# A change to a kernel

A Trainium2 kernel in Tile. Each change is traced through the code before it is run; then its result is given, and at the end why.

## The kernel

This version passes the check below.

~~~python
from contextlib import ExitStack
import concourse.bass as bass
import concourse.tile as tile
from concourse import mybir
from concourse.bass import ts
from concourse.masks import make_identity
from concourse._compat import with_exitstack
FP = mybir.dt.float32
I32 = mybir.dt.int32
AF = mybir.ActivationFunctionType
ALU = mybir.AluOpType
AX = mybir.AxisListType
PSUM = bass.MemoryType.PSUM
P = 128
EPS = 1e-5
L2_EPS = 1e-12
HEADS = 16
SCALE = 16.0
ROOT_SCALE = 4.0
FAR = -3.0e38
@with_exitstack
def tile_adaln_attention_moe(
    ctx: ExitStack,
    tc: tile.TileContext,
    x: bass.AP,
    g_norm: bass.AP,
    wq: bass.AP,
    wkv: bass.AP,
    wout: bass.AP,
    g_out: bass.AP,
    router: bass.AP,
    w1: bass.AP,
    w2: bass.AP,
    cT: bass.AP,
    wmod: bass.AP,
    out: bass.AP,
):
    nc = tc.nc
    B, N, D = x.shape
    DC = D // P
    T = B * N
    NT = T // P
    TPB = N // P
    HID = wq.shape[1]
    DH = HID // HEADS
    QB = 512
    QT = QB // P
    NBLK = T // QB
    NJ = N // P
    PAIR = 2
    E = router.shape[1]
    I2 = w1.shape[2]
    I = I2 // 2
    FC = E * I // P
    IR = I - P
    TOP = 2
    SETS = ((0, (NBLK - 1) * QT), ((NBLK - 1) * QT, NT))
    def tiles_for(n):
        return (TOP * n * P + E * (P - 1)) // P
    NM = [tiles_for(t1 - t0) for t0, t1 in SETS]
    MOST = max(t1 - t0 for t0, t1 in SETS)
    xt = x.rearrange("b (t p) d -> p (b t) d", p=P)
    ot = out.rearrange("b (t p) d -> p (b t) d", p=P)
    const = ctx.enter_context(tc.tile_pool(name="const", bufs=1))
    keep = ctx.enter_context(tc.tile_pool(name="keep", bufs=1))
    xs = keep.tile([P, NT, D], FP, name="xs")
    WEIGHT, TO, BATCH, ROW = D, D + 1, D + 2, D + 4
    rows = keep.tile([P, NT, ROW], FP, name="rows")
    hT = rows[:, :, :D].rearrange("p t (c q) -> p t c q", q=P)
    chosen = keep.tile([P, NT, TOP, E], FP, name="chosen")
    share = keep.tile([P, NT], FP, name="share")
    place = keep.tile([P, NT, TOP], FP, name="place")
    place_i = keep.tile([P, NT, TOP], I32, name="place_i")
    second_to = keep.tile([P, NT], I32, name="second_to")
    at_w1 = [keep.tile([P, n], I32, name=f"at_w1_{i}") for i, n in enumerate(NM)]
    at_w2 = [keep.tile([P, n], I32, name=f"at_w2_{i}") for i, n in enumerate(NM)]
    wkv_sb = const.tile([P, DC, 2 * DH], FP, name="wkv_sb")
    wq_sb = const.tile([P, DC, HID], FP, tag="wq", name="wq_sb")
    wout_sb = const.tile([P, HEADS, D], FP, name="wout_sb")
    rt_sb = const.tile([P, DC, E], FP, name="rt_sb")
    cT_sb = const.tile([P, DC, B], FP, name="cT_sb")
    gn_col = const.tile([P, DC], FP, name="gn_col")
    wmod_sb = keep.tile([P, DC, 6 * D], FP, tag="w1", name="wmod_sb")
    wmod_in = wmod.rearrange("(c p) n -> p c n", p=P)
    wq_in = wq.rearrange("(c p) n -> p c n", p=P)
    nc.sync.dma_start(out=cT_sb, in_=cT.rearrange("(c p) b -> p c b", p=P))
    for t in range(PAIR):
        nc.sync.dma_start(out=xs[:, t, :], in_=xt[:, t, :])
    nc.sync.dma_start(out=wmod_sb[:, :, : 2 * D], in_=wmod_in[:, :, : 2 * D])
    for t in range(PAIR, QT):
        nc.sync.dma_start(out=xs[:, t, :], in_=xt[:, t, :])
    nc.sync.dma_start(out=gn_col, in_=g_norm.rearrange("(c p) -> p c", p=P))
    nc.sync.dma_start(out=wkv_sb, in_=wkv.rearrange("(c p) n -> p c n", p=P))
    nc.sync.dma_start(out=wq_sb[:, :, :QB], in_=wq_in[:, :, :QB])
    for t in range(QT, TPB):
        nc.sync.dma_start(out=xs[:, t, :], in_=xt[:, t, :])
    nc.sync.dma_start(out=wq_sb[:, :, QB:], in_=wq_in[:, :, QB:])
    nc.sync.dma_start(out=wmod_sb[:, :, 2 * D :], in_=wmod_in[:, :, 2 * D :])
    nc.sync.dma_start(out=xs[:, TPB:, :], in_=xt[:, TPB:, :])
    nc.sync.dma_start(out=wout_sb, in_=wout.rearrange("(h p) n -> p h n", p=P))
    nc.sync.dma_start(out=rt_sb, in_=router.rearrange("(c p) e -> p c e", p=P))
    ident = const.tile([P, P], FP, name="ident")
    make_identity(nc, ident)
    ones = const.tile([P, P], FP, name="ones")
    nc.vector.memset(ones, 1.0)
    before = const.tile([P, P], FP, name="before")
    nc.gpsimd.affine_select(
        before, ones, [[1, P]], ALU.is_gt, 0.0, base=0, channel_multiplier=-1
    )
    counts = const.tile([P, NM[0]], FP, name="counts")
    for m in range(NM[0]):
        nc.vector.memset(counts[:, m : m + 1], float(m))
    minus_half = const.tile([P, QT], FP, name="minus_half")
    nc.vector.memset(minus_half, -0.5)
    for i, (t0, t1) in enumerate(SETS):
        first_to = rows[:, t0:t1, TO].bitcast(I32)
        nc.gpsimd.iota(
            second_to[:, t0:t1], [[TOP * P, t1 - t0]], base=0, channel_multiplier=TOP
        )
        nc.vector.tensor_copy(first_to, second_to[:, t0:t1])
        nc.vector.tensor_scalar(second_to[:, t0:t1], second_to[:, t0:t1], 1, None, ALU.add)
    for b in range(B):
        nc.vector.memset(rows[:, b * TPB : (b + 1) * TPB, BATCH:], float(b))
    empty_to = const.tile([P, len(SETS)], I32, name="empty_to")
    for i, (t0, t1) in enumerate(SETS):
        nc.gpsimd.iota(
            empty_to[:, i : i + 1], [[0, 1]], base=TOP * (t1 - t0) * P, channel_multiplier=1
        )
    rank = const.tile([P, E], FP, name="rank")
    for e in range(E):
        nc.vector.memset(rank[:, e : e + 1], float(E - e))
    one_ca = const.tile([P, B, D], FP, name="one_ca")
    sa = const.tile([P, B, D], FP, name="sa")
    gg = const.tile([P, B, D], FP, name="gg")
    gb = const.tile([P, B, D], FP, name="gb")
    one_cb = const.tile([P, D], FP, name="one_cb")
    sb = const.tile([P, D], FP, name="sb")
    def rsqrt(out, src, scale, add):
        nc.gpsimd.tensor_scalar(out, src, scale, add, ALU.mult, ALU.add)
        nc.gpsimd.tensor_tensor(out, out, minus_half[:, : out.shape[1]], ALU.pow)
    def statistics(pool, rows, n, name):
        mv = pool.tile([P, QT, 2], FP, tag="mv", name=f"mv_{name}")[:, :n, :]
        for i, row in enumerate(rows):
            st = pool.tile([P, 6], FP, tag="st", name=f"st_{name}_{i}")
            nc.vector.bn_stats(st, row)
            nc.vector.bn_aggr(mv[:, i, :], st)
        rs = pool.tile([P, QT], FP, tag="rs", name=f"rs_{name}")[:, :n]
        rsqrt(rs, mv[:, :, 1], 1.0, EPS)
        return mv, rs
    dram = ctx.enter_context(tc.tile_pool(name="dram", bufs=1, space=bass.MemoryType.DRAM))
    sorted_x = [dram.tile([n * P, ROW], FP, name=f"sorted_x{i}") for i, n in enumerate(NM)]
    results = [
        dram.tile([(TOP * (t1 - t0) + 1) * P, D], FP, name=f"results{i}")
        for i, (t0, t1) in enumerate(SETS)
    ]
    EARLY = 3
    mx = ctx.enter_context(tc.tile_pool(name="mx", bufs=1))
    with ExitStack() as attn:
        big = attn.enter_context(tc.tile_pool(name="big", bufs=1))
        work = attn.enter_context(tc.tile_pool(name="work", bufs=2))
        small = attn.enter_context(tc.tile_pool(name="small", bufs=4))
        ps_s = attn.enter_context(tc.tile_pool(name="ps_s", bufs=3, space=PSUM))
        ps_o = attn.enter_context(tc.tile_pool(name="ps_o", bufs=2, space=PSUM))
        ps_m = attn.enter_context(tc.tile_pool(name="ps_m", bufs=3, space=PSUM))
        gout_bc = work.tile([P, QT, D], FP, tag="proj", name="gout_bc", bufs=1)[:, 0, :]
        nc.sync.dma_start(out=gout_bc, in_=g_out.partition_broadcast(P))
        sc = small.tile([P, DC, B], FP, tag="sc", name="sc", bufs=1)
        nc.scalar.activation(sc, cT_sb, AF.Silu)
        scb = work.tile([P, DC, B, P], FP, tag="scb", name="scb", bufs=1)
        nc.vector.tensor_copy(scb, sc.unsqueeze(3).to_broadcast([P, DC, B, P]))
        def mod_row(b, lo, n, name):
            ps = ps_m.tile([P, 2 * D], FP, tag="mm", name=f"{name}_{b}")
            for c in range(DC):
                nc.tensor.matmul(
                    ps[:, :n],
                    scb[:, c, b, :],
                    wmod_sb[:, c, lo : lo + n],
                    start=(c == 0),
                    stop=(c == DC - 1),
                )
            return ps
        def modulate_in(b):
            ps = mod_row(b, 0, 2 * D, "s_c")
            nc.vector.tensor_scalar(one_ca[:, b, :], ps[:, D:], 1.0, None, ALU.add)
            nc.scalar.copy(sa[:, b, :], ps[:, :D])
        def gate(dst, b, lo, name):
            ps = mod_row(b, lo, D, name)
            g = work.tile([P, D], FP, tag="h", name=f"g_{name}{b}")
            nc.vector.tensor_copy(g, ps[:, :D])
            mag = work.tile([P, D], FP, tag="z", name=f"mag_{name}{b}")
            nc.vector.scalar_tensor_tensor(mag, g, -1.0, g, ALU.mult, ALU.max)
            nc.vector.tensor_scalar(mag, mag, 0.25, None, ALU.max)
            nc.vector.tensor_scalar(g, g, 0.0, 2.0, ALU.is_ge, ALU.mult)
            nc.vector.scalar_tensor_tensor(dst, g, -1.0, mag, ALU.add, ALU.mult)
        def gate_a(b):
            gate(gg[:, b, :], b, 2 * D, "ga")
            nc.vector.tensor_tensor(gg[:, b, :], gg[:, b, :], gout_bc, ALU.mult)
        def gate_b(b):
            gate(gb[:, b, :], b, 5 * D, "gb")
        def modulate_moe(b):
            ps = mod_row(b, 3 * D, 2 * D, "s_b")
            nc.vector.tensor_scalar(one_cb, ps[:, D:], 1.0, None, ALU.add)
            nc.scalar.copy(sb, ps[:, :D])
        def clear_sorted():
            for i, (n, to) in enumerate(zip(NM, sorted_x)):
                zero = work.tile([P, ROW], FP, tag="h", name=f"zero_{i}")
                nc.vector.memset(zero, 0.0)
                nc.vector.tensor_copy(zero[:, TO : TO + 1].bitcast(I32), empty_to[:, i : i + 1])
                nc.sync.dma_start(
                    out=to.rearrange("(m p) d -> p m d", p=P),
                    in_=zero.unsqueeze(1).to_broadcast([P, n, ROW]),
                )
        w1_at = []
        def load_w1():
            w1_sb = keep.tile([P, E, DC, I2], FP, tag="w1", name="w1_sb")
            w1_in = w1.rearrange("(c p) e i -> p e c i", p=P)
            for c in range(DC):
                nc.sync.dma_start(out=w1_sb[:, :, c, :], in_=w1_in[:, :, c, :])
            w1_at.append(w1_sb)
        def load_w2():
            w2s = const.tile([P, E, 2, D], FP, tag="wq", name="w2s")
            w2_in = w2.rearrange("(e i) n -> i e n", i=I)
            nc.gpsimd.memset(w2s[:, :, 1, :], 0.0)
            nc.sync.dma_start(out=w2s[:, :, 0, :], in_=w2_in[:P])
            nc.sync.dma_start(out=w2s[:IR, :, 1, :], in_=w2_in[P:])
            w1_at.append(w2s)
        kT = big.tile([P, T], FP, name="kT")
        vs = big.tile([P, NT, DH], FP, name="vs")
        def normalised(src, n, scale, name):
            sq = work.tile([P, n, DH], FP, tag="sq", name=f"sq_{name}", bufs=1)
            rn = small.tile([P, n], FP, tag="rn", name=f"rn_{name}")
            nc.scalar.activation(sq, src, AF.Square)
            nc.vector.tensor_reduce(rn, sq, AX.X, ALU.add)
            rsqrt(rn, rn, 1.0 / ROOT_SCALE**2, L2_EPS / (scale * ROOT_SCALE) ** 2)
            vn = work.tile([P, n, DH], FP, tag=f"vn{n}", name=f"vn_{name}")
            nc.vector.tensor_tensor(
                vn, src, rn.unsqueeze(2).to_broadcast([P, n, DH]), ALU.mult
            )
            return vn
        z_of, kn_of = {}, {}
        def norm_in(t, h, mv, rs, i):
            b = t // TPB
            nc.vector.scalar_tensor_tensor(
                h, xs[:, t, :], mv[:, i, 0:1], one_ca[:, b, :], ALU.subtract, ALU.mult
            )
            nc.vector.scalar_tensor_tensor(
                h, h, rs[:, i : i + 1], sa[:, b, :], ALU.mult, ALU.add
            )
        def norm_again(t, h, mv, rs, i):
            z = work.tile([P, D], FP, tag="z", name=f"z_{t}")
            nc.vector.tensor_scalar(
                z, h, mv[:, i, 0:1], rs[:, i : i + 1], ALU.subtract, ALU.mult
            )
            z_of[t] = z
        def key_value(t, pool, tag):
            z = z_of.pop(t)
            tp = ps_m.tile([P, DC, P], FP, tag="mm", name=f"tp_{t}")
            for c in range(DC):
                nc.tensor.transpose(tp[:, c, :], z[:, ts(c, P)], ident)
            for c in range(DC):
                nc.scalar.activation(
                    hT[:, t, c, :], tp[:, c, :], AF.Copy, scale=gn_col[:, c : c + 1]
                )
            kv = pool.tile([P, 2, DH], FP, tag=tag, name=f"kv_{t}")
            for c in range(DC):
                nc.tensor.matmul(
                    kv.rearrange("p a d -> p (a d)"),
                    hT[:, t, c, :],
                    wkv_sb[:, c, :],
                    start=(c == 0),
                    stop=(c == DC - 1),
                )
            nc.scalar.copy(vs[:, t, :], kv[:, 1, :])
            return kv
        def normalised_keys(tiles, kvs):
            rn = small.tile([P, QT], FP, tag="rn", name=f"rnk_{tiles[0]}")[:, : len(tiles)]
            for i, kv in enumerate(kvs):
                sq = work.tile([P, HG, DH], FP, tag="sq", name=f"sqk_{tiles[i]}", bufs=1)
                nc.scalar.activation(sq[:, 0, :], kv[:, 0, :], AF.Square, accum_out=rn[:, i : i + 1])
            rsqrt(rn, rn, 1.0 / ROOT_SCALE**2, L2_EPS / ROOT_SCALE**2)
            for i, kv in enumerate(kvs):
                kn = work.tile([P, DH], FP, tag="vn1", name=f"vnk_{tiles[i]}")
                nc.vector.tensor_scalar(kn, kv[:, 0, :], rn[:, i : i + 1], None, ALU.mult)
                kn_of[tiles[i]] = kn
        def prep_norm(t):
            mv, rs = statistics(small, [xs[:, t, :]], 1, f"p{t}")
            h = work.tile([P, D], FP, tag="h", name=f"h_{t}")
            norm_in(t, h, mv, rs, 0)
            mv, rs = statistics(small, [h], 1, f"n{t}")
            norm_again(t, h, mv, rs, 0)
        def prep_kv(t):
            normalised_keys([t], [key_value(t, ps_m, "mm")])
        def prep_key(t):
            kp = ps_m.tile([P, P], FP, tag="mm", name=f"kp_{t}")
            nc.tensor.transpose(kp, kn_of.pop(t), ident)
            nc.scalar.copy(kT[:, ts(t, P)], kp)
        HG = QB // DH
        NG = HEADS // HG
        CW = P // HG
        class Queries:
            def __init__(self, blk):
                self.blk = blk
                self.groups = []
                self.units = [(g, i) for g in range(NG) for i in range(QT)]
                self.made = []
            def make(self, pool=ps_m, tag="mm"):
                g, i = self.units.pop(0)
                q = pool.tile([P, HG, DH], FP, tag=tag, name=f"q_{self.blk}_{i}_{g}")
                for c in range(DC):
                    nc.tensor.matmul(
                        q.rearrange("p h d -> p (h d)"),
                        hT[:, self.blk * QT + i, c, :],
                        wq_sb[:, c, ts(g, QB)],
                        start=(c == 0),
                        stop=(c == DC - 1),
                    )
                self.made.append((g, i, normalised(q, HG, SCALE, f"q{self.blk}_{i}_{g}")))
            def turn(self, only_act=False):
                g, i, qn = self.made.pop(0)
                tp = ps_m.tile([P, HG, P], FP, tag="mm", name=f"qp_{self.blk}_{i}_{g}")
                for j in range(HG):
                    nc.tensor.transpose(tp[:, j, :], qn[:, j, :], ident)
                if i == 0:
                    self.groups.append(
                        big.tile([P, HG, QB], FP, tag="qT", name=f"qT_{self.blk}_{g}", bufs=NG + 1)
                    )
                dst = self.groups[g][:, :, ts(i, P)]
                if i % 2 and not only_act:
                    nc.vector.tensor_copy(dst, tp)
                else:
                    nc.scalar.copy(dst, tp)
            def head(self, h):
                return self.groups[h // HG][:, h % HG, :]
        def attention(blk, q, steps, besides):
            b = blk * QB // N
            sums, outs, probs = {}, {}, {}
            left = {h: NJ for h in range(HEADS)}
            def score(h, j):
                s = ps_s.tile([P, QB], FP, tag="s", name=f"s_{blk}_{h}_{j}")
                nc.tensor.matmul(
                    s, kT[:, ts(b * NJ + j, P)], q.head(h), start=True, stop=True
                )
                p = work.tile([P, QB], FP, tag="p", name=f"p_{blk}_{h}_{j}", bufs=4)
                nc.scalar.activation(p, s, AF.Exp)
                probs[h, j] = p
            def gather(h, j):
                p = probs.pop((h, j))
                if j == 0:
                    outs[h] = ps_o.tile([P, QB], FP, tag="o", name=f"o_{blk}_{h}")
                    sums[h] = work.tile(
                        [P, QB], FP, tag="sum", name=f"sum_{blk}_{h}", bufs=HG + 1
                    )
                    probs[h] = p
                nc.tensor.matmul(
                    outs[h], vs[:, b * NJ + j, :], p, start=(j == 0), stop=(j == NJ - 1)
                )
                if j:
                    first = probs.pop(h) if j == 1 else sums[h]
                    nc.vector.tensor_tensor(sums[h], first, p, ALU.add)
                if j == NJ - 1:
                    nc.scalar.copy(q.head(h), outs.pop(h))
            def close(h0):
                den = ps_m.tile([P, QB], FP, tag="mm", name=f"den_{blk}_{h0}")
                for i in range(HG):
                    nc.tensor.matmul(
                        den[i * CW : (i + 1) * CW, :],
                        ones[:, :CW],
                        sums.pop(h0 + i),
                        start=True,
                        stop=True,
                    )
                rden = work.tile([P, QB], FP, tag="rden", name=f"rden_{blk}_{h0}", bufs=1)
                nc.vector.reciprocal(rden, den)
                spread = dram.tile([HG, QB], FP, tag="rden", name=f"spread_{blk}_{h0}", bufs=2)
                nc.sync.dma_start(out=spread, in_=rden[::CW, :])
                for i in range(HG):
                    wide = work.tile(
                        [P, QB], FP, tag="wide", name=f"wide_{blk}_{h0 + i}", bufs=HG
                    )
                    nc.sync.dma_start(out=wide, in_=spread[i, :].partition_broadcast(P))
                    nc.vector.tensor_tensor(
                        q.head(h0 + i), q.head(h0 + i), wide, ALU.mult
                    )
            AHEAD = 2
            for s in steps[:AHEAD]:
                score(*s)
            for n, (h, j) in enumerate(steps):
                for f in besides.pop(n, ()):
                    f()
                if n + AHEAD < len(steps):
                    score(*steps[n + AHEAD])
                gather(h, j)
                if j == 2 and h and h % HG == 0:
                    close(h - HG)
            assert not besides
            return lambda: close(HEADS - HG)
        def project(blk, q, last):
            o = work.tile([P, QT, D], FP, tag="proj", name=f"proj_{blk}", bufs=1)
            def heads(ps, i, lo, hi):
                for h in range(lo, hi):
                    nc.tensor.matmul(
                        ps,
                        q.head(h)[:, ts(i, P)],
                        wout_sb[:, h, :],
                        start=(h == 0),
                        stop=(h == HEADS - 1),
                    )
            first = HEADS - HG
            ps = [ps_m.tile([P, D], FP, tag="mm", name=f"pr_{blk}_{i}") for i in range(2)]
            heads(ps[0], 0, 0, 3)
            last()
            heads(ps[0], 0, 3, first)
            heads(ps[1], 1, 0, first)
            for i in range(2):
                heads(ps[i], i, first, HEADS)
                nc.scalar.copy(o[:, i, :], ps[i])
            for i in range(2, QT):
                ps = ps_m.tile([P, D], FP, tag="mm", name=f"pr_{blk}_{i}")
                heads(ps, i, 0, HEADS)
                nc.scalar.copy(o[:, i, :], ps)
            return o
        class Settle:
            def __init__(self, blk, o):
                self.blk, self.o = blk, o
                self.ls = keep.tile([P, QT, E], FP, tag="ls", name=f"ls_{blk}")
                self.pools(work, small, ps_m, "mm")
            def pools(self, wide, small, psum, tag):
                self.wide, self.small, self.psum, self.tag = wide, small, psum, tag
            def of_outputs(self):
                o = self.o
                self.mv, self.rs = statistics(
                    small, [o[:, i, :] for i in range(QT)], QT, f"o{self.blk}"
                )
            def residual(self, i0, i1):
                blk, o = self.blk, self.o
                b = blk * QB // N
                t0 = blk * QT
                for i in range(i0, i1):
                    nc.vector.tensor_scalar(
                        o[:, i, :], o[:, i, :], self.mv[:, i, 0:1], self.rs[:, i : i + 1],
                        ALU.subtract, ALU.mult,
                    )
                    nc.vector.tensor_tensor(o[:, i, :], o[:, i, :], gg[:, b, :], ALU.mult)
                at = xs[:, t0 + i0 : t0 + i1, :]
                nc.vector.tensor_tensor(at, at, o[:, i0:i1, :], ALU.add)
            def norms(self):
                blk = self.blk
                self.mv, self.rs = statistics(
                    self.small, [xs[:, blk * QT + i, :] for i in range(QT)], QT, f"x{blk}"
                )
            def logits(self, i):
                t = self.blk * QT + i
                row = rows[:, t, :D]
                nc.vector.scalar_tensor_tensor(
                    row, xs[:, t, :], self.mv[:, i, 0:1], one_cb, ALU.subtract, ALU.mult
                )
                nc.vector.scalar_tensor_tensor(
                    row, row, self.rs[:, i : i + 1], sb, ALU.mult, ALU.add
                )
                tp = self.psum.tile([P, DC, P], FP, tag=self.tag, name=f"tp2_{t}")
                for c in range(DC):
                    nc.tensor.transpose(tp[:, c, :], row[:, ts(c, P)], ident)
                rT = self.wide.tile([P, DC, P], FP, tag="h", name=f"rT_{t}")
                nc.scalar.copy(rT, tp)
                lg = self.psum.tile([P, E], FP, tag=self.tag, name=f"lg_{t}")
                for c in range(DC):
                    nc.tensor.matmul(
                        lg, rT[:, c, :], rt_sb[:, c, :], start=(c == 0), stop=(c == DC - 1)
                    )
                nc.vector.tensor_copy(self.ls[:, i, :], lg)
            def weights(self):
                blk, ls = self.blk, self.ls
                t0 = blk * QT
                def wide(a):
                    return a.unsqueeze(2).to_broadcast([P, QT, E])
                def largest(k):
                    m = self.small.tile([P, QT], FP, tag="m", name=f"m_{blk}_{k}")
                    at = chosen[:, t0 : t0 + QT, k, :]
                    nc.vector.tensor_reduce(m, ls, AX.X, ALU.max)
                    nc.vector.tensor_tensor(at, ls, wide(m), ALU.is_equal)
                    nc.vector.tensor_tensor(
                        at, at, rank.unsqueeze(1).to_broadcast([P, QT, E]), ALU.mult
                    )
                    r = self.small.tile([P, QT], FP, tag="r", name=f"r_{blk}_{k}")
                    nc.vector.tensor_reduce(r, at, AX.X, ALU.max)
                    nc.vector.tensor_tensor(at, at, wide(r), ALU.is_equal)
                    return m, at
                m1, at1 = largest(0)
                nc.vector.scalar_tensor_tensor(ls, at1, FAR, ls, ALU.mult, ALU.add)
                m2, at2 = largest(1)
                p1, e2 = rows[:, t0 : t0 + QT, WEIGHT], share[:, t0 : t0 + QT]
                nc.vector.tensor_tensor(e2, m2, m1, ALU.subtract)
                nc.scalar.activation(e2, e2, AF.Exp)
                nc.vector.tensor_scalar(p1, e2, 1.0, None, ALU.add)
                nc.vector.reciprocal(p1, p1)
                nc.vector.tensor_tensor(e2, e2, p1, ALU.mult)
        filled = [keep.tile([P, E], FP, name=f"filled_{i}") for i in range(len(SETS))]
        for f in filled:
            nc.vector.memset(f, 0.0)
        end = keep.tile([P, E], FP, name="end")
        filled_in = filled
        def count(blk, filled, work, psum, tag):
            t0 = blk * QT
            n = QT * TOP
            pairs = chosen[:, t0 : t0 + QT].rearrange("p t k e -> p (t k) e")
            ps = psum.tile([P, 2, n, E], FP, tag=tag, name=f"count_{blk}")
            for i, m in enumerate((before, ones)):
                nc.tensor.matmul(
                    ps[:, i].rearrange("p n e -> p (n e)"),
                    m,
                    pairs.rearrange("p n e -> p (n e)"),
                    start=True,
                    stop=True,
                )
            own = work.tile([P, n, E], FP, tag="z", name=f"own_{blk}")
            for i in range(n):
                nc.vector.tensor_tensor(own[:, i], ps[:, 0, i], filled, ALU.add)
                nc.vector.tensor_tensor(filled, filled, ps[:, 1, i], ALU.add)
            nc.vector.tensor_tensor(own, own, pairs, ALU.mult)
            nc.vector.tensor_reduce(
                place[:, t0 : t0 + QT].rearrange("p t k -> p (t k)"), own, AX.X, ALU.add
            )
        def bases(i, work):
            t0, t1 = SETS[i]
            filled = filled_in[i]
            over = work.tile([P, E, MOST], FP, tag="z", name=f"over_{i}")
            nc.vector.tensor_scalar(
                over, counts[:, :MOST].unsqueeze(1).to_broadcast([P, E, MOST]), float(P), None, ALU.mult
            )
            nc.vector.tensor_tensor(
                over, filled.unsqueeze(2).to_broadcast([P, E, MOST]), over, ALU.is_gt
            )
            nc.vector.tensor_reduce(filled, over, AX.X, ALU.add)
            nc.vector.tensor_copy(end[:, 0:1], filled[:, 0:1])
            for e in range(1, E):
                nc.vector.tensor_tensor(
                    end[:, e : e + 1], end[:, e - 1 : e], filled[:, e : e + 1], ALU.add
                )
            nc.vector.tensor_tensor(filled, end, filled, ALU.subtract)
            nc.vector.tensor_scalar(filled, filled, float(P), None, ALU.mult)
            n = (t1 - t0) * TOP
            base = work.tile([P, n, E], FP, tag="h", name=f"base_{i}")
            nc.vector.tensor_tensor(
                base,
                chosen[:, t0:t1].rearrange("p t k e -> p (t k) e"),
                filled.unsqueeze(1).to_broadcast([P, n, E]),
                ALU.mult,
            )
            first = work.tile([P, n], FP, tag="z", name=f"first_{i}")
            nc.vector.tensor_reduce(first, base, AX.X, ALU.add)
            nc.vector.tensor_tensor(
                place_i[:, t0:t1].rearrange("p t k -> p (t k)"),
                place[:, t0:t1].rearrange("p t k -> p (t k)"),
                first,
                ALU.add,
            )
            n = NM[i]
            past = work.tile([P, n, E], FP, tag="h", name=f"past_{i}")
            nc.vector.tensor_tensor(
                past,
                counts[:, :n].unsqueeze(2).to_broadcast([P, n, E]),
                end.unsqueeze(1).to_broadcast([P, n, E]),
                ALU.is_ge,
            )
            owner = work.tile([P, n], FP, tag="z", name=f"owner_{i}")
            nc.vector.tensor_reduce(owner, past, AX.X, ALU.add)
            nc.vector.tensor_scalar(owner, owner, float(E - 1), None, ALU.min)
            nc.vector.tensor_scalar(at_w1[i], owner, float(DC * I2), None, ALU.mult)
            nc.vector.tensor_scalar(at_w2[i], owner, float(2 * D), None, ALU.mult)
        def scatter(to, i, t):
            nc.gpsimd.indirect_dma_start(
                out=sorted_x[i],
                out_offset=bass.IndirectOffsetOnAxis(ap=to, axis=0),
                in_=rows[:, t, :],
                in_offset=None,
            )
        def scatter_some(k, t, n):
            to = work.tile([P, HG, DH], I32, tag="sq", name=f"to_{k}_{t}", bufs=1)[:, 0, :n]
            nc.vector.tensor_copy(to, place_i[:, t : t + n, k])
            for i in range(n):
                scatter(to[:, i : i + 1], 0, t + i)
        def choose_second(t0, t1):
            nc.gpsimd.tensor_copy(rows[:, t0:t1, WEIGHT], share[:, t0:t1])
            nc.gpsimd.tensor_copy(rows[:, t0:t1, TO].bitcast(I32), second_to[:, t0:t1])
        def warm(n, name):
            ps = ps_m.tile([P, QB], FP, tag="mm", name=f"warm_{name}")
            for _ in range(n):
                nc.tensor.matmul(
                    ps.rearrange("p (a b) -> p a b", b=P),
                    ones,
                    ones.unsqueeze(1).to_broadcast([P, QB // P, P]),
                    start=True,
                    stop=True,
                )
        q = Queries(0)
        pairs = [list(range(t, t + PAIR)) for t in range(0, QT, PAIR)]
        first = [statistics(small, [xs[:, t, :] for t in ts2], PAIR, f"p{ts2[0]}") for ts2 in pairs]
        warm(3, "a")
        modulate_in(0)
        warm(5, "b")
        second, hs = [], {}
        for ts2, (mv, rs) in zip(pairs, first):
            both = work.tile([P, QB], FP, tag="p", name=f"h_{ts2[0]}", bufs=4)
            for i, t in enumerate(ts2):
                hs[t] = both[:, ts(i, D)]
                norm_in(t, hs[t], mv, rs, i)
            second.append(statistics(small, [hs[t] for t in ts2], PAIR, f"n{ts2[0]}"))
        for n, (ts2, (mv, rs)) in enumerate(zip(pairs, second)):
            for i, t in enumerate(ts2):
                norm_again(t, hs[t], mv, rs, i)
            normalised_keys(ts2, [key_value(t, ps_o, "o") for t in ts2])
            for t in ts2:
                q.make(ps_s, "s")
            if n:
                for t in ts2:
                    q.turn(True)
            for t in ts2:
                prep_key(t)
        for t in ts2:
            q.turn(True)
        HALF = NJ // 2
        settle = None
        for blk in range(NBLK):
            steps = [(h, j) for h in range(HEADS) for j in range(NJ)]
            if blk == 0:
                steps[: 2 * NJ] = [
                    (h, j + k) for k in (0, HALF) for h in range(2) for j in range(HALF)
                ]
            besides = {n: [] for n in range(len(steps))}
            def at(h, j, f, *a):
                besides[h * NJ + j].append(lambda: f(*a))
            after = Queries(blk + 1) if blk + 1 < NBLK else None
            for h in range(HEADS):
                src = q if h < HEADS - HG else after
                if src is not None:
                    at(h, 0, src.make)
                    at(h, 4, src.turn)
            if settle is not None:
                for i in range(QT):
                    at(1 + i, 2, settle.logits, i)
                at(1 + QT, 2, settle.weights)
                at(1 + QT, 4, count, blk - 1, filled[0], work, ps_m, "mm")
            if blk == 0:
                for i, t in enumerate(range(QT, TPB)):
                    at(0, i, prep_norm, t)
                    at(0, i + 1, prep_kv, t)
                    at(0, i + 2, prep_key, t)
                for b in range(B):
                    at(2 + b, 3, gate_a, b)
                    at(2 + b, 6, gate_b, b)
                at(5, 3, modulate_moe, 0)
                at(5, 6, modulate_in, 1)
            if blk == 1:
                at(9, 0, clear_sorted)
            if blk == N // QB:
                at(QT + 3, 2, modulate_moe, 1)
                at(9, 0, load_w1)
            if blk == NBLK - 1:
                at(QT + 2, 2, bases, 0, work)
                times = [(k, t) for k in range(TOP) for t in range(0, SETS[0][1], 3)]
                for n, (k, t) in enumerate(times):
                    if k and not t:
                        at(QT + 3 + n, 2, choose_second, *SETS[0])
                    at(QT + 3 + n, 3, scatter_some, k, t, 3)
                at(HEADS - HG + 1, 0, load_w2)
            for t in range(TPB, NT):
                h = 8 + t - TPB
                if blk == 0:
                    at(h, 1, prep_norm, t)
                    at(h, 3, prep_kv, t)
                    at(h, 6, prep_key, t)
            last = attention(blk, q, steps, besides)
            settle = Settle(blk, project(blk, q, last))
            settle.of_outputs()
            if after is not None:
                settle.residual(0, QT)
                settle.norms()
            q = after
        w1_sb, w2s = w1_at
    with ExitStack() as moe:
        mg = moe.enter_context(tc.tile_pool(name="mg", bufs=3))
        ms = moe.enter_context(tc.tile_pool(name="ms", bufs=2))
        my = moe.enter_context(tc.tile_pool(name="my", bufs=4))
        ps_u = moe.enter_context(tc.tile_pool(name="ps_u", bufs=3, space=PSUM))
        ps_t = moe.enter_context(tc.tile_pool(name="ps_t", bufs=3, space=PSUM))
        ps_y = moe.enter_context(tc.tile_pool(name="ps_y", bufs=2, space=PSUM))
        TURNS = 3
        acts = [mg.tile([P, 2 * P], FP, name=f"sact_{i}", bufs=1) for i in range(TURNS)]
        for a in acts:
            nc.gpsimd.memset(a[:, I:], 0.0)
        w1_flat = w1_sb.rearrange("p e c i -> p (e c i)")
        w2_flat = w2s.rearrange("p e c d -> p (e c d)")
        last = (E - 1) * DC * I2
        RING = 12
        PRE = 7
        FETCH = sum(NM) - 1 - PRE
        def row_buffer(name):
            return mg.tile([P, TOP * D], FP, tag="x", name=name, bufs=RING)
        class Sorted:
            def __init__(self, i, m):
                self.i, self.at = i, m
                self.m = m + sum(NM[:i])
                if self.m < EARLY:
                    self.x = mx.tile([P, ROW], FP, name=f"x_{self.m}")
                else:
                    self.x = row_buffer(f"x_{self.m}")[:, :ROW]
                nc.sync.dma_start(out=self.x, in_=sorted_x[i][ts(m, P), :])
            def turn(self):
                m = self.m
                tp = ps_t.tile([P, DC, P], FP, tag="t", name=f"xp_{m}")
                for c in range(DC):
                    nc.tensor.transpose(tp[:, c, :], self.x[:, ts(c, P)], ident)
                self.xT = mg.tile([P, DC, P], FP, tag="xT", name=f"xT_{m}")
                nc.scalar.copy(self.xT, tp)
            def up(self):
                m = self.m
                at = nc.values_load(
                    at_w1[self.i][0:1, self.at : self.at + 1],
                    engines=[mybir.EngineType.PE],
                    min_val=0,
                    max_val=last,
                    skip_runtime_bounds_check_because="the expert's number is clamped",
                )
                u = ps_u.tile([P, I2], FP, tag="u", name=f"su_{m}")
                for c in range(DC):
                    nc.tensor.matmul(
                        u,
                        self.xT[:, c, :],
                        w1_flat[:, c * I2 :][:, bass.ds(at, I2)],
                        start=(c == 0),
                        stop=(c == DC - 1),
                    )
                g = mg.tile([P, I], FP, tag="g", name=f"sg_{m}")
                nc.scalar.activation(g, u[:, :I], AF.Silu)
                self.act = acts[m % TURNS]
                nc.vector.tensor_tensor(self.act[:, :I], g, u[:, I:], ALU.mult)
            def turn_back(self):
                m = self.m
                tp = ps_t.tile([P, 2, P], FP, tag="t", name=f"ap_{m}")
                for c in range(2):
                    nc.tensor.transpose(tp[:, c, :], self.act[:, ts(c, P)], ident)
                self.actT = mg.tile([P, 2, P], FP, tag="sactT", name=f"sactT_{m}")
                nc.scalar.copy(self.actT, tp)
            def down(self):
                m = self.m
                at = nc.values_load(
                    at_w2[self.i][0:1, self.at : self.at + 1],
                    engines=[mybir.EngineType.PE],
                    min_val=0,
                    max_val=(E - 1) * 2 * D,
                    skip_runtime_bounds_check_because="the expert's number is clamped",
                )
                y = ps_y.tile([P, D], FP, tag="y", name=f"sy_{m}")
                for c in range(2):
                    nc.tensor.matmul(
                        y,
                        self.actT[:, c, :],
                        w2_flat[:, c * D :][:, bass.ds(at, D)],
                        start=(c == 0),
                        stop=(c == 1),
                    )
                ysb = mg.tile([P, D], FP, tag="ysb", name=f"ysb_{m}", bufs=4)
                nc.vector.scalar_tensor_tensor(
                    ysb, y, self.x[:, WEIGHT : WEIGHT + 1], self.gate, ALU.mult, ALU.mult
                )
                nc.gpsimd.indirect_dma_start(
                    out=results[self.i],
                    out_offset=bass.IndirectOffsetOnAxis(
                        ap=self.x[:, TO : TO + 1].bitcast(I32), axis=0
                    ),
                    in_=ysb,
                    in_offset=None,
                )
            def gates(self):
                if self.i:
                    self.gate = gb[:, B - 1, :]
                    return
                self.gate = mg.tile([P, D], FP, tag="gate", name=f"gate_{self.m}")
                nc.vector.scalar_tensor_tensor(
                    self.gate, gb_more, self.x[:, BATCH : BATCH + 1], gb[:, 0, :],
                    ALU.mult, ALU.add,
                )
        def fetch(t):
            i = 0 if t < SETS[0][1] else 1
            at = t - SETS[i][0]
            y = row_buffer(f"y_{t}").rearrange("p (k d) -> p k d", k=TOP)
            nc.sync.dma_start(
                out=y,
                in_=results[i][TOP * at * P : TOP * (at + 1) * P, :].rearrange(
                    "(p k) d -> p k d", k=TOP
                ),
            )
            return y
        def combine(t, y):
            res = my.tile([P, D], FP, tag="res", name=f"res_{t}")
            nc.vector.tensor_tensor(res, y[:, 0, :], y[:, 1, :], ALU.add)
            nc.vector.tensor_tensor(res, res, xs[:, t, :], ALU.add)
            nc.sync.dma_start(out=ot[:, t, :], in_=res)
        settle.pools(mg, ms, ps_t, "t")
        gb_more = mg.tile([P, D], FP, name="gb_more", bufs=1)
        nc.vector.tensor_tensor(gb_more, gb[:, 1, :], gb[:, 0, :], ALU.subtract)
        which = [(i, m) for i, n in enumerate(NM) for m in range(n)]
        tiles = []
        fetched = []
        LAG = 4
        for m in range(len(which) + LAG):
            while len(tiles) < min(m + 1 + PRE, len(which)):
                tiles.append(Sorted(*which[len(tiles)]))
            if m < len(tiles):
                tiles[m].turn()
            if 0 <= m - 1 < len(tiles):
                tiles[m - 1].up()
            if 0 <= m - 3 < len(tiles):
                tiles[m - 3].gates()
                tiles[m - 3].turn_back()
            if 0 <= m - LAG < len(tiles):
                tiles[m - LAG].down()
            if m < QT:
                settle.residual(m, m + 1)
            elif m == QT:
                settle.norms()
            elif QT < m <= 2 * QT:
                settle.logits(m - QT - 1)
            elif m == 2 * QT + 1:
                settle.weights()
            elif m == 2 * QT + 2:
                count(NBLK - 1, filled[1], mg, ps_t, "t")
            elif m == 2 * QT + 3:
                bases(1, mg)
                for k in range(TOP):
                    if k:
                        choose_second(*SETS[1])
                    for t in range(*SETS[1]):
                        scatter(place_i[:, t, k : k + 1], 1, t)
            t = m - FETCH
            if 0 <= t < SETS[0][1]:
                fetched.append((t, fetch(t)))
            if t >= 2 and fetched:
                combine(*fetched.pop(0))
        while fetched:
            combine(*fetched.pop(0))
        for t in range(*SETS[1]):
            fetched.append((t, fetch(t)))
        while fetched:
            combine(*fetched.pop(0))
_OUT = ((2, 1024, 256), "float32")
def kernel(**inputs):
    import numpy as np
    import concourse.bacc as bacc
    from concourse.bass_utils import run_bass_kernel_spmd
    w2 = np.asarray(inputs["L0_ffn_w2"])
    laid = [
        ("x", inputs["L0_attn_x"]),
        ("g_norm", inputs["L0_attn_g_norm"]),
        ("wq", inputs["L0_attn_Wq"]),
        ("wkv", inputs["L0_attn_Wkv"]),
        ("wout", inputs["L0_attn_Wout"]),
        ("g_out", inputs["L0_attn_g_out"]),
        ("router", np.asarray(inputs["L0_ffn_router_w"]).T),
        ("w1", np.asarray(inputs["L0_ffn_w1"]).transpose(2, 0, 1)),
        ("w2", w2.transpose(0, 2, 1).reshape(-1, w2.shape[1])),
        ("cT", np.asarray(inputs["L0_c"]).T),
        ("wmod", inputs["L0_wmod"]),
    ]
    nc = bacc.Bacc("TRN2", target_bir_lowering=False, num_devices=1)
    arrays, args = {}, []
    for name, a in laid:
        a = np.ascontiguousarray(a)
        arrays[f"in_{name}_dram"] = a
        args.append(
            nc.dram_tensor(
                f"in_{name}_dram", a.shape, mybir.dt.from_np(a.dtype), kind="ExternalInput"
            ).ap()
        )
    shape, dtype = _OUT
    args.append(
        nc.dram_tensor(
            "out_dram", shape, mybir.dt.from_np(np.dtype(dtype)), kind="ExternalOutput"
        ).ap()
    )
    with tile.TileContext(nc) as tc:
        tile_adaln_attention_moe(tc, *args)
    r = run_bass_kernel_spmd(nc, [arrays], core_ids=[0])
    return r.results[0]["out_dram"]
~~~

## The check

Each version is built for the chip and then run in the instruction-level simulator with its race detector on. The run must end, and the outputs must be finite and agree with the reference within bounds. A version can fail by a data race, a semaphore race, a deadlock, NaN or inf, wrong values, a read of memory that it has not written, or a refusal by the build. The simulator fills memory that was never written with NaN and refuses most reads of bytes that still belong to an earlier tile. Tile gives a tile its slot at its first write; tiles of one tag take their slots in the order in which the code first writes them, while other ready work may be reordered; a deadlock over slots is found when the kernel is built.

## Change 1, to the kernel above

~~~diff
--- before.py
+++ after.py
@@ -121,11 +121,6 @@
         nc.vector.tensor_scalar(second_to[:, t0:t1], second_to[:, t0:t1], 1, None, ALU.add)
     for b in range(B):
         nc.vector.memset(rows[:, b * TPB : (b + 1) * TPB, BATCH:], float(b))
-    empty_to = const.tile([P, len(SETS)], I32, name="empty_to")
-    for i, (t0, t1) in enumerate(SETS):
-        nc.gpsimd.iota(
-            empty_to[:, i : i + 1], [[0, 1]], base=TOP * (t1 - t0) * P, channel_multiplier=1
-        )
     rank = const.tile([P, E], FP, name="rank")
     for e in range(E):
         nc.vector.memset(rank[:, e : e + 1], float(E - e))
@@ -150,9 +145,27 @@
     dram = ctx.enter_context(tc.tile_pool(name="dram", bufs=1, space=bass.MemoryType.DRAM))
     sorted_x = [dram.tile([n * P, ROW], FP, name=f"sorted_x{i}") for i, n in enumerate(NM)]
     results = [
-        dram.tile([(TOP * (t1 - t0) + 1) * P, D], FP, name=f"results{i}")
+        dram.tile([(TOP * (t1 - t0) + NM[i]) * P, D], FP, name=f"results{i}")
         for i, (t0, t1) in enumerate(SETS)
     ]
+    class Scattered:
+        def __init__(self, name):
+            self.name, self.all = name, []
+        def add(self, ins):
+            ins = ins.ins
+            tc.declare_no_dep(ins, group=self.name, reason="each writes rows of its own")
+            tc.add_to_no_dep_group(self.name, ins)
+            self.all.append(ins)
+        def read(self, ins):
+            for s in self.all:
+                tc.add_manual_dep(
+                    ins.ins,
+                    s.name,
+                    mybir.DependencyInfo(mybir.DependencyClass.Sync, mybir.DependencyReason.DATA),
+                    reason="reads what they wrote",
+                )
+    into_x = [Scattered(f"into_x{i}") for i in range(len(SETS))]
+    into_results = [Scattered(f"into_results{i}") for i in range(len(SETS))]
     EARLY = 3
     mx = ctx.enter_context(tc.tile_pool(name="mx", bufs=1))
     with ExitStack() as attn:
@@ -202,14 +215,17 @@
             nc.vector.tensor_scalar(one_cb, ps[:, D:], 1.0, None, ALU.add)
             nc.scalar.copy(sb, ps[:, :D])
         def clear_sorted():
+            zero = work.tile([P, ROW], FP, tag="h", name="zero")
+            nc.vector.memset(zero, 0.0)
             for i, (n, to) in enumerate(zip(NM, sorted_x)):
-                zero = work.tile([P, ROW], FP, tag="h", name=f"zero_{i}")
-                nc.vector.memset(zero, 0.0)
-                nc.vector.tensor_copy(zero[:, TO : TO + 1].bitcast(I32), empty_to[:, i : i + 1])
-                nc.sync.dma_start(
-                    out=to.rearrange("(m p) d -> p m d", p=P),
-                    in_=zero.unsqueeze(1).to_broadcast([P, n, ROW]),
-                )
+                by_tile = to.rearrange("(m p) d -> p m d", p=P)
+                nc.sync.dma_start(out=by_tile, in_=zero.unsqueeze(1).to_broadcast([P, n, ROW]))
+                nobody = work.tile([P, n, 1], I32, tag="z", name=f"nobody_{i}")
+                nc.gpsimd.iota(
+                    nobody, [[P, n]], base=TOP * (SETS[i][1] - SETS[i][0]) * P, channel_multiplier=1
+                )
+                with nc.allow_non_contiguous_dma(reason="one number of each row"):
+                    nc.sync.dma_start(out=by_tile[:, :, TO : TO + 1].bitcast(I32), in_=nobody)
         w1_at = []
         def load_w1():
             w1_sb = keep.tile([P, E, DC, I2], FP, tag="w1", name="w1_sb")
@@ -568,12 +584,13 @@
             nc.vector.tensor_scalar(at_w1[i], owner, float(DC * I2), None, ALU.mult)
             nc.vector.tensor_scalar(at_w2[i], owner, float(2 * D), None, ALU.mult)
         def scatter(to, i, t):
-            nc.gpsimd.indirect_dma_start(
+            ins = nc.gpsimd.indirect_dma_start(
                 out=sorted_x[i],
                 out_offset=bass.IndirectOffsetOnAxis(ap=to, axis=0),
                 in_=rows[:, t, :],
                 in_offset=None,
             )
+            into_x[i].add(ins)
         def scatter_some(k, t, n):
             to = work.tile([P, HG, DH], I32, tag="sq", name=f"to_{k}_{t}", bufs=1)[:, 0, :n]
             nc.vector.tensor_copy(to, place_i[:, t : t + n, k])
@@ -680,6 +697,8 @@
     with ExitStack() as moe:
         mg = moe.enter_context(tc.tile_pool(name="mg", bufs=3))
         ms = moe.enter_context(tc.tile_pool(name="ms", bufs=2))
+        RING = 18
+        mr = moe.enter_context(tc.tile_pool(name="mr", bufs=RING))
         my = moe.enter_context(tc.tile_pool(name="my", bufs=4))
         ps_u = moe.enter_context(tc.tile_pool(name="ps_u", bufs=3, space=PSUM))
         ps_t = moe.enter_context(tc.tile_pool(name="ps_t", bufs=3, space=PSUM))
@@ -691,11 +710,9 @@
         w1_flat = w1_sb.rearrange("p e c i -> p (e c i)")
         w2_flat = w2s.rearrange("p e c d -> p (e c d)")
         last = (E - 1) * DC * I2
-        RING = 12
         PRE = 7
-        FETCH = sum(NM) - 1 - PRE
         def row_buffer(name):
-            return mg.tile([P, TOP * D], FP, tag="x", name=name, bufs=RING)
+            return mr.tile([P, TOP * D], FP, tag="x", name=name)
         class Sorted:
             def __init__(self, i, m):
                 self.i, self.at = i, m
@@ -704,7 +721,8 @@
                     self.x = mx.tile([P, ROW], FP, name=f"x_{self.m}")
                 else:
                     self.x = row_buffer(f"x_{self.m}")[:, :ROW]
-                nc.sync.dma_start(out=self.x, in_=sorted_x[i][ts(m, P), :])
+                load = nc.sync.dma_start(out=self.x, in_=sorted_x[i][ts(m, P), :])
+                into_x[i].read(load)
             def turn(self):
                 m = self.m
                 tp = ps_t.tile([P, DC, P], FP, tag="t", name=f"xp_{m}")
@@ -760,10 +778,10 @@
                         stop=(c == 1),
                     )
                 ysb = mg.tile([P, D], FP, tag="ysb", name=f"ysb_{m}", bufs=4)
-                nc.vector.scalar_tensor_tensor(
+                self.evicted = nc.vector.scalar_tensor_tensor(
                     ysb, y, self.x[:, WEIGHT : WEIGHT + 1], self.gate, ALU.mult, ALU.mult
                 )
-                nc.gpsimd.indirect_dma_start(
+                ins = nc.gpsimd.indirect_dma_start(
                     out=results[self.i],
                     out_offset=bass.IndirectOffsetOnAxis(
                         ap=self.x[:, TO : TO + 1].bitcast(I32), axis=0
@@ -771,6 +789,7 @@
                     in_=ysb,
                     in_offset=None,
                 )
+                into_results[self.i].add(ins)
             def gates(self):
                 if self.i:
                     self.gate = gb[:, B - 1, :]
@@ -784,12 +803,13 @@
             i = 0 if t < SETS[0][1] else 1
             at = t - SETS[i][0]
             y = row_buffer(f"y_{t}").rearrange("p (k d) -> p k d", k=TOP)
-            nc.sync.dma_start(
+            load = nc.sync.dma_start(
                 out=y,
                 in_=results[i][TOP * at * P : TOP * (at + 1) * P, :].rearrange(
                     "(p k) d -> p k d", k=TOP
                 ),
             )
+            into_results[i].read(load)
             return y
         def combine(t, y):
             res = my.tile([P, D], FP, tag="res", name=f"res_{t}")
@@ -801,7 +821,7 @@
         nc.vector.tensor_tensor(gb_more, gb[:, 1, :], gb[:, 0, :], ALU.subtract)
         which = [(i, m) for i, n in enumerate(NM) for m in range(n)]
         tiles = []
-        fetched = []
+        fetched, have = [], 0
         LAG = 4
         for m in range(len(which) + LAG):
             while len(tiles) < min(m + 1 + PRE, len(which)):
@@ -832,17 +852,19 @@
                         choose_second(*SETS[1])
                     for t in range(*SETS[1]):
                         scatter(place_i[:, t, k : k + 1], 1, t)
-            t = m - FETCH
-            if 0 <= t < SETS[0][1]:
-                fetched.append((t, fetch(t)))
-            if t >= 2 and fetched:
-                combine(*fetched.pop(0))
-        while fetched:
-            combine(*fetched.pop(0))
-        for t in range(*SETS[1]):
-            fetched.append((t, fetch(t)))
-        while fetched:
-            combine(*fetched.pop(0))
+            n = (m - (len(which) - 1 - PRE) + 1) * 4 // 3
+            for t in range(have, min(n, SETS[0][1])):
+                fetched.append((m, t, fetch(t)))
+                have = t + 1
+            while fetched and fetched[0][0] <= m - 2:
+                with tc.issue_after(tiles[m - LAG].evicted.ins):
+                    combine(*fetched.pop(0)[1:])
+        assert have == SETS[0][1]
+        for _, t, y in fetched:
+            combine(t, y)
+        fetched = [(t, fetch(t)) for t in range(*SETS[1])]
+        for t, y in fetched:
+            combine(t, y)
 _OUT = ((2, 1024, 256), "float32")
 def kernel(**inputs):
     import numpy as np
~~~

### Trace

1. Hunks in the diff's order.
 - `empty_to` and its two iotas are removed from `const`.
 - `results[i]` grows from `TOP*n + 1` to `TOP*n + NM[i]` blocks of 128 rows. A class `Scattered` lifts dependencies between scatters and adds edges for readers.
 - `clear_sorted` uses one `zero` tile (tag "h"), an iota tile `nobody` per set (tag "z") and a second DMA into column `TO`.
 - `scatter` and the scatter in `down` register themselves; the loads in `Sorted` and `fetch` call `read`.
 - The row buffers move to a pool `mr` with 18 slots instead of 12. `FETCH` goes, fetch pacing becomes 4 per 3 trips, and `combine` sits under `issue_after`.

2. Shapes. D=256, NT=16, TPB=8, QT=4, NBLK=4 and SETS=((0,12),(12,16)). E is not printed as a number; NM[0]=24+E-1 and NM[1]=8+E-1. With E=8 as a working value, NM=[31,15], 46 tiles in all.

3. Removed name. `empty_to` was read only in the old `clear_sorted`, whose replacement reads `nobody`. No reader of the old name is left in the printed code.

4. Empty-row destinations. The iota gives base + m*128 + p with base=2*12*128=3072 for set 0. The last value is 3072+30*128+127=7039, and `results[0]` has (24+31)*128=7040 rows. For set 1 the base is 1024, the last value 1024+14*128+127=2943, and there are (8+15)*128=2944 rows. No index leaves either tensor.

5. Could two unordered scatters into `results` meet on a row? Real rows carry 2*(t*128+p) for the first choice and that plus one for the second, so each token and choice has its own number. An unfilled row of `sorted_x` keeps the number of its own position m*128+p, above all real ones. Previously padding rows of different tiles shared 128 rows, which would collide without ordering; the second index `[[P, n]]` separates them. Within `sorted_x` itself, `place_i` is a running count per expert plus an expert base rounded to 128, so its rows are distinct too.

6. `clear_sorted` order. The zero DMA writes all of `by_tile`, and the second DMA overwrites column TO. Both are ordinary writes of one DRAM tile, outside any group, so the overlap is ordered by Tile's WAW tracking. The Trainium skill's DMA page says the same queue would not order them, so the semaphore matters here, and nothing declares it away. `nobody` is [P,31,1] I32, 124 bytes, under the 1024-byte "z" slot; `zero` is 1040 bytes, as before. The iota writes SBUF from GpSimd, which is legal. The DMA of 4-byte runs makes 31*128=3968 elements over 16 engines, 248 each, far below 65,535. The output has a trailing dim of 1 while the pattern lists one dim; the element counts are equal at 31. No printed line shows the builder's shape check, so this remains a small build risk.

7. Could a scatter run before the clear ends? The group `into_x0` holds only scatters. The first scatter still depends on the clear DMAs, which never enter the group. Any scatter that comes behind it on the GpSimd queue is issued after the first, which cannot be issued until its wait passes, so that issue follows the clear's completion. No completion order among scatters is needed, by step 5.

8. Source hazards on `rows`. `choose_second` rewrites WEIGHT and TO after the k=0 scatters have read them. Those GpSimd copies are not group members, so their WAR edges stay, as do the RAW edges into the k=1 scatters. The `to` tile (tag "sq", one slot) is released only after its scatters, which are accessors of it; `ysb` and `self.x` likewise.

9. Do readers see every scatter? With members mutually independent, one edge to the newest is no edge to the rest. `read` loops over `self.all` and adds a Sync edge from the load to each.
 - Is the list complete at each call? Set 0: all 24 scatters of block 3 precede the first `Sorted`. Set 1: scatters are traced at m=11, after that trip's while has made 19 tiles; the first set 1 tile, index 31, is made at m=24. Complete.
 - For `results[0]`: the first fetch is when (m-38+1)*4//3 reaches 1, at m=38. `down` has by then run for tiles up to 34, past tile 30. In general the first fetch is at m=len-8 with downs to len-12, which needs NM[1]≥11, so E≥4. For E=8 the list is full. Set 1 is fetched after the loop, when all downs are traced.

10. Pacing. n is 1, 2, 4, 5, 6, 8, 9, 10, 12 for m=38..46, so `have` is 12 at m=46 and the assert holds. Combines run when the entry is two trips old: m=40 to 48, and the loop ends at m=49. `tiles[m - LAG].evicted` at m=40 is tile 36, set by `down` earlier in that trip; at m=49 it would be tile 45, which exists.

11. Slots of `mr`. Tiles 3..45 take allocations 0..42, the last load being traced at m=38 before the first fetch. Fetch t is allocation 43+t and needs allocation 25+t, tile 28+t. At t=0 that is tile 28, down at m=32; at t=11, tile 39, down at m=43, before m=46. Set 1 fetches take 55..58 and need tiles 40..43, all done.
 - Can `issue_after` close a cycle? The combine at trip m waits for the eviction of tile m-4. That eviction needs `ysb`, PSUM and x slots whose releases come from tiles' own instructions; no set 0 fetch or combine frees anything it needs. All loads precede fetches in slot order, so no loop arises.

12. Space. 18*2048=36,864 bytes replace 24,576. With E=8, the MoE pools hold about 24 KiB in `mg`, 36 KiB in `mr`, 4 KiB in `my`. The attention pools they replace hold 56 KiB in `big` (40 KiB for five qT slots) plus over 40 KiB in `work`. The MoE phase stays well below the peak already fitted, and the attention phase does not grow.

13. Semaphores. Unserialised SWDGE scatters may now be in flight together. The DMA page warns about two in-flight DMAs sharing one semaphore. Every increment and wait here is generated by Tile, and the new edges are class `Sync`, so they enter that mechanism; no hand-written wait is added. The inner behaviour of `declare_no_dep` is not printed.

14. Values. Padding rows are zero with weight 0 and give zero results. `fetch` reads only rows below TOP*n*P, all written by real rows. The combine sum is unchanged.

15. Weighing. No fault was followed to a failure. The riskiest new access is the set of unordered scatters into `results`, closed by `[[P, n]]` in the iota together with the loop over `self.all` in `read`. What remains is how the detector treats indirect writes and the build check on `nobody`. The forecast is a pass.

Verdict before the run: it passes the check (chance of passing: 79 in 100).

### Result

The version passed the check.

## Why change 1 passed

A near version failed with a data race:

~~~text
RaceCondition: Single-core race (core 0)
WRITE(results0_170) without proper synchronization with prior op WRITE(results0_170) that updates DMASW3_49 to 64, but this WRITE only waited on DMASW3_49 >= 48. Both are SDMA packets (numbered per (queue, engine) ring, over the whole run, in the order their producers registered them): prior is packet #27 on SWDGE queue 0 (qPoolDynamic) engine 8; current is packet #30 on SWDGE queue 0 (qPoolDynamic) engine 8: same ring (engine 8), but no packet from #27 up to (not including) #30 carries DMB or WB, and a bit on the later packet itself orders nothing before it. Remedy: DMB or WB on the earlier p [cut]
[cut]
~~~

From that version to this one:

~~~diff
--- before.py
+++ after.py
@@ -122,9 +122,4 @@
     for b in range(B):
         nc.vector.memset(rows[:, b * TPB : (b + 1) * TPB, BATCH:], float(b))
-    empty_to = const.tile([P, len(SETS)], I32, name="empty_to")
-    for i, (t0, t1) in enumerate(SETS):
-        nc.gpsimd.iota(
-            empty_to[:, i : i + 1], [[0, 1]], base=TOP * (t1 - t0) * P, channel_multiplier=1
-        )
     rank = const.tile([P, E], FP, name="rank")
     for e in range(E):
@@ -151,5 +146,5 @@
     sorted_x = [dram.tile([n * P, ROW], FP, name=f"sorted_x{i}") for i, n in enumerate(NM)]
     results = [
-        dram.tile([(TOP * (t1 - t0) + 1) * P, D], FP, name=f"results{i}")
+        dram.tile([(TOP * (t1 - t0) + NM[i]) * P, D], FP, name=f"results{i}")
         for i, (t0, t1) in enumerate(SETS)
     ]
@@ -221,12 +216,15 @@
             nc.scalar.copy(sb, ps[:, :D])
         def clear_sorted():
+            zero = work.tile([P, ROW], FP, tag="h", name="zero")
+            nc.vector.memset(zero, 0.0)
             for i, (n, to) in enumerate(zip(NM, sorted_x)):
-                zero = work.tile([P, ROW], FP, tag="h", name=f"zero_{i}")
-                nc.vector.memset(zero, 0.0)
-                nc.vector.tensor_copy(zero[:, TO : TO + 1].bitcast(I32), empty_to[:, i : i + 1])
-                nc.sync.dma_start(
-                    out=to.rearrange("(m p) d -> p m d", p=P),
-                    in_=zero.unsqueeze(1).to_broadcast([P, n, ROW]),
-                )
+                by_tile = to.rearrange("(m p) d -> p m d", p=P)
+                nc.sync.dma_start(out=by_tile, in_=zero.unsqueeze(1).to_broadcast([P, n, ROW]))
+                nobody = work.tile([P, n, 1], I32, tag="z", name=f"nobody_{i}")
+                nc.gpsimd.iota(
+                    nobody, [[P, n]], base=TOP * (SETS[i][1] - SETS[i][0]) * P, channel_multiplier=1
+                )
+                with nc.allow_non_contiguous_dma(reason="one number of each row"):
+                    nc.sync.dma_start(out=by_tile[:, :, TO : TO + 1].bitcast(I32), in_=nobody)
         w1_at = []
         def load_w1():
~~~

The riskiest point is `into_results[self.i].add(ins)`: it declares the scatters of one group independent, so no two of them may write the same row. Real rows are distinct through `[[TOP * P, t1 - t0]]` with `channel_multiplier=TOP` and the added one.

Unfilled rows need their own numbers too. The passing version gives them `[[P, n]]` from `TOP * (SETS[i][1] - SETS[i][0]) * P`, and the results tensor grows to `NM[i]` spare blocks.

The near version lacks exactly these lines. There `empty_to` uses `[[0, 1]]`, and one `zero` tile is broadcast over all n tiles. Row p of every tile therefore names the same one of 128 spare rows, in a tensor with one spare block.

Its message reports two writes to `results0_170` on one ring: the later waited for `DMASW3_49 >= 48`, not 64. It names no rows, but the lines that differ change only the spare rows' numbers and their room, and the version with distinct numbers passes, so they are spare rows.

The deciding rule is in the message (the same ring without DMB or WB does not order one write behind another) and agrees with the Trainium skill's DMA page: two DMAs through one engine are not ordered. On a chip (not run) the near fault should not reach the output: `fetch` reads only rows below the spare block, and empty rows carry zeros.

The trace in hindsight. The forecast was right. Step 5 decided it: it found that padding rows of different tiles formerly shared 128 rows and that `[[P, n]]` separates them, which is what the near version's run shows. Step 4's bounds, 7039 in 7040 rows and 2943 in 2944, recount correctly for E=8, as do the pacing of step 10 and the slots of step 11.



E=8 in step 2 is a working value, since E is not printed, so the numbers of steps 4, 6 and 9 to 12 rest on it; the argument of step 5 does not. The result settles the doubt over the build check on `nobody` and, for this checker, over how unordered indirect writes are treated. The inside of `declare_no_dep` stays unprinted.

To carry over. When scatters are declared independent, check that every row they write is distinct across all of them, including the dump rows given to padding, and that the target has room for those rows.
